# A change to a kernel

A Trainium2 kernel in raw Bass. Each change is traced through the code before it is run; then its result is given, and at the end why.

## The inputs

The reference program's inputs, by name, type and shape:

~~~text
x: float32 [8, 256, 512]
ctx_2048: float32 [8, 256, 512]
mask_BxS2_ff1: float32 [8, 256]
L0_xattn_Wq: float32 [512, 512]
L0_xattn_bq: float32 [512]
L0_xattn_Wk: float32 [512, 512]
L0_xattn_bk: float32 [512]
L0_xattn_Wv: float32 [512, 512]
L0_xattn_bv: float32 [512]
L0_xattn_Wqf: float32 [64, 32]
L0_xattn_Wkf: float32 [64, 32]
L0_xattn_Wo: float32 [512, 512]
L0_xattn_bo: float32 [512]
L0_ffn_w_gate: float32 [2048, 512]
L0_ffn_w_up: float32 [2048, 512]
L0_ffn_w_down: float32 [512, 2048]
L0_ffn_subln_weight: float32 [2048]
~~~

## The kernel

This version passes the check below. Parts that the changes do not touch are left out, as marked.

~~~python
from contextlib import ExitStack
from itertools import groupby
import numpy as np
import concourse.bass as bass
from concourse import mybir
from concourse.alu_op_type import AluOpType as ALU
ACT = mybir.ActivationFunctionType
F32 = mybir.dt.float32
F32R = mybir.dt.float32r
BF16 = mybir.dt.bfloat16
AX_X = mybir.AxisListType.X
P = 128
NB = 8
T = 256
H = 512
KC = H // P
NP = 8
FI = 2048
HF = FI // 2
VW = 66
VP = 68
NT = NB * T // P
WARM = 13
TERNARY_AFTER = ((2, "kv"), (3, "values"), (5, "values"))
Y_ON_DVE = tuple(range(32))
YK_ON_DVE = (30,)
YB_ON_ACT = (27, 28, 29, 31)
HIGH_BANKS = (27, 29, 31)
HALVED = (14, 15)
TAIL = "D9 G12.0:a Q0123 K MG12.0:b,G12.1,D10 S0 S1 G13.0 G13.1 G14.0 G14.1 G15.0 G15.1 B012345 D11 D12 D13 D14 D15"
MAGIC = 12582912.0
COST = {
    "pe": {"kT#.#.#.#": 0.1135, "v#.#.#.#": 0.2285, "kf#.#.#": 0.118, "kv#.#.#.#": 0.06, "qT#.#.#.#": 0.117, "qf#.#.#.#": 0.118,
           "pr#.#.#": 0.229, "at#.#.#": 0.0475, "G#.#": 0.2157, "G#.#.#.#": 0.2157, "U#.#": 0.2157, "U#.#.#.#": 0.2157, "D#.#": 0.2157,
           "oT#.#": 0.109, "xT#.#": 0.109},
    "act": {
        "R#": 0.91, "RR#": 0.96, "Wk.hi#": 0.54, "Wo.hi#": 0.96, "Wq.hi#": 0.96, "Wv.hi#": 0.54, "ctx#.hi#": 0.95, "feat.hi": 0.43,
        "fpad.hi": 0.33, "kT#.#.hi": 0.36, "kv#.#": 0.2, "kvh#.even": 0.33, "kvh#.odd": 0.34, "oT#.hi": 0.49,
        "qT#.#.copy": 0.36, "qT#.#.hi": 0.36, "qf#.#.hi": 0.48, "w#.#.abs": 1.91, "w#.#.fma": 1.99, "xT#.hi": 0.48, "xq#.m": 0.71,
        "yk#": 1.15, "zz#": 1.05,
    },
    "dve": {
        "Wk.lo#": 0.61, "Wo.lo#": 1.16, "Wq.lo#": 1.14, "Wv.lo#": 0.67, "Y#": 1.13, "Z#": 1.14, "am#": 0.6, "ctx#.lo#": 1.13,
        "dn#.#": 0.08, "feat.lo": 0.36, "fpad.lo": 0.34, "kT#.#.lo": 0.39, "kf#.#.rows": 0.67, "kvl#.even": 0.34, "kvl#.odd": 0.34,
        "ln#.#.agg": 0.09, "ln#.#.bst": 0.6, "oT#.lo": 0.6, "on#.#": 0.34, "qT#.#.lo": 0.39, "qf#.#.lo": 0.6, "rd#.#": 0.11, "sx#": 0.12,
        "sy#": 0.08, "v#.#.rows": 0.61, "w#.#.min": 1.14, "w#.#.tern": 0.6, "w#.mean": 0.06, "w#.scale": 0.14, "w#.sum": 0.07, "x#.#": 0.6,
        "xT#.lo": 0.6, "xm#": 0.46, "xn#": 0.46, "xq#.b": 0.33, "y#": 0.66, "y#.#": 0.39, "yb#": 0.6, "yk#": 0.72, "ym#": 1.13,
        "zeros": 0.24,
    },
    "pool": {
        "CW": 0.25, "Y#": 2.33, "c#": 0.22, "cc#": 0.1, "cm#": 0.03, "crs#": 0.18, "kk#": 0.1, "kvh#": 1.5, "kvl#": 1.52,
        "ln#.#.rstd": 0.53, "ln#.#.var": 0.1, "mx#": 0.29, "ones": 0.09, "rs#": 0.47, "so#": 0.16, "ss#": 0.11, "sx#": 0.25, "sxi#": 0.2,
        "syi#": 0.22, "ve#": 0.17, "xbo#": 1.44,
    },
}
LAND = {"xqT#": 2.5, "yqT#": 4.3, "yqT#.#": 3.2}
SLACK = 0.1
URGENT = {}
HOLDS = ("Y", "xbo", "kvh", "kvl")
HELD = ("kk", "kvl", "xn", "xm", "yb", "yk")
def kind(name):
    return "".join("#" if d else "".join(g) for d, g in groupby(name, str.isdigit))
class Plan:
    def __init__(self):
        self.steps = []
        self.index = {}
    def add(self, lane, name, cost, waits, fn, dma=None):
        waits = [w for w in waits if w]
        assert name not in self.index, name
        self.index[name] = len(self.steps)
        self.steps.append((lane, name, cost, waits, fn, dma))
        return name
# ... lines 73 to 78 left out
        for i, (lane, _, _, waits, _, _) in enumerate(self.steps):
# ... lines 80 to 95 left out
        before = list(missing)
# ... lines 97 to 157 left out
        at = {}
# ... lines 159 to 195 left out
        def sync(e):
            run("sp", e)
            e.wait_ge(dma_sems["out"], issued["out"])
        block.sync(sync)
def xattn_bitffn_kernel(nc, x_d, ctx_d, wk_d, wv_d, wq_d, wo_d, feat_d, small_d, bv_d, bo_d, g_d, wg_d, wu_d, wd_d, out_d):
    pl = Plan()
    add = pl.add
    dma_names = ["xqT0", "xqT1", "xqT2", "yqT0", "yqT1", "yqT2", "yqT3"] + [f"yqH{i}.{hh}" for i in HALVED for hh in range(2)]
    with ExitStack() as es:
        def sb(name, shape, dt):
            return es.enter_context(nc.sbuf_tensor(name, shape, dt))
        ps = es.enter_context(nc.psum_tensor("ps", [P, 8, 512], F32))
        small = sb("small", [P, 152], F32)
        eye, bq, bk, mask = small[:, 0:128], small[:, 128:132], small[:, 132:136], small[:, 136:152]
        kvc = sb("kvc", [P, NB, NP, 33], F32)
        cm = sb("cm", [P, 4], F32)
        wsum = sb("wsum", [P, 12], F32)
        wst = sb("wst", [P, 16], F32)
        st = sb("st", [P, 2, NT, 6], F32)
        mv = sb("mv", [P, 2, NT, 2], F32)
        lnv = sb("lnv", [P, 2, NT], F32)
        rstd = sb("rstd", [P, 2, NT], F32)
        tk = sb("tk", [P, 18, NT], F32)
        dn = sb("dn", [P, 2, 16], F32)
        rd = sb("rd", [P, 2, 16], F32)
        AM, SXI, SX, SX3, CC, C2, S0, S1, SS, VE, RS, CRS, M0, M1, MX, SYI, SO, KK = range(18)
        sy = sb("sy", [P, NT], F32)
        es.enter_context(nc.sbuf_tensor("pad352", [P, 88], F32, side="right"))
        fth = es.enter_context(nc.sbuf_tensor("fth", [P, 384], F32R, side="right"))
        ftl = es.enter_context(nc.sbuf_tensor("ftl", [P, 512], F32R, side="right"))
        with ExitStack() as queries:
            wqh = queries.enter_context(nc.sbuf_tensor("wqh", [P, KC, H], F32R, side="right"))
            wql = queries.enter_context(nc.sbuf_tensor("wql", [P, KC, H], F32R, side="right"))
        yqTq = es.enter_context(nc.sbuf_tensor("yqTq", [P, 16, P], BF16, side="right"))
        es.enter_context(nc.sbuf_tensor("kept", [P, 3072], F32, side="right"))
        woh = sb("woh", [P, KC, H], F32R)
        wol = sb("wol", [P, KC, H], F32R)
        qoh = sb("qoh", [P, 1024], F32R)
        qol = sb("qol", [P, 1024], F32R)
        tern = [sb(n, [P, 4 * FI], BF16) for n in ("tg", "tu", "td")]
        g_b = sb("g_b", [P, FI], F32)
        bo_b = sb("bo_b", [P, H], F32)
        xs = sb("xs", [P, NT, H], F32)
        xn = sb("xn", [P, 2, H], F32)
        top = es.enter_context(ExitStack())
        aph = top.enter_context(nc.sbuf_tensor("aph", [P, 2048], F32R))
        apl = top.enter_context(nc.sbuf_tensor("apl", [P, 2048], F32R))
        with ExitStack() as early:
            def sbk(name, shape, dt):
                return early.enter_context(nc.sbuf_tensor(name, shape, dt))
# ... lines 246 to 248 left out
            wkl = sbk("wkl", [P, KC, H], F32R)
            kp = sbk("kp", [P, 2, 1024], F32)
            vt = sbk("vt", [P, 4, NP, VP], F32)
            fpd = sbk("fpd", [P, 256], F32R)
            bv_b = bo_b
            fraw = kp[:, 0, 0:640]
        def sbt(name, shape, dt):
            return top.enter_context(nc.sbuf_tensor(name, shape, dt))
        kvh = sbt("kvh", [P, NP, VW], F32R)
        kvl = sbt("kvl", [P, NP, VW], F32R)
        qy = sbt("qy", [P, 1024], F32R)
        rb = sbt("rb", [P, HF], F32)
        zb = sbt("zb", [P, 3, HF], F32)
# ... lines 262 to 270 left out
        LATE = NT - 3
# ... lines 272 to 274 left out
        def zbuf(u):
            z = zuser[u]
            before = [w for w in range(u) if zuser[w] == z]
            return zbe[:, :] if z == 3 else zb[:, z, :], before[-1] if before else None
        def yqT(i):
            return yqTq[:, :, :] if i == NT - 1 else yqTe[:, i - LATE, :, :] if i in (LATE, LATE + 1) else yqT2[:, i % 2, :, :]
        def f32(ap):
            return ap.bitcast(F32)
        def dma(name, mb, waits, out, in_, sem):
            if sem not in dma_names:
                dma_names.append(sem)
            return add("sp", name, 2.9 * mb, waits, lambda e: e.dma_start(out, in_), sem)
        def mm(name, cost, waits, out, lhsT, rhs, start, stop):
            return add("pe", name, cost, waits, lambda e: e.matmul(out, lhsT, rhs, start=start, stop=stop))
        def act(name, cost, waits, out, in_, func, **kw):
            return add("act", name, cost, waits, lambda e: e.activation(out, in_, func, **kw))
        def tt(lane, name, cost, waits, out, a, b, op):
            return add(lane, name, cost, waits, lambda e: e.tensor_tensor(out, a, b, op))
        def ts(lane, name, cost, waits, out, a, s1, s2, op0, op1):
            return add(lane, name, cost, waits, lambda e: e.tensor_scalar(out, a, s1, s2, op0, op1))
        def stt(name, cost, waits, out, a, s, b, op0, op1):
            return add("dve", name, cost, waits, lambda e: e.scalar_tensor_tensor(out, a, s, b, op0, op1))
        def recip(name, cost, waits, out, a):
            return add("dve", name, cost, waits, lambda e: e.reciprocal(out, a))
        def products(tag, cost, waits, out, left, right, first=True, last=True):
            (lh, ll), (rh, rl) = left, right
            mm(tag + ".0", cost, waits, out, lh, rh, first, False)
            mm(tag + ".1", cost, [], out, lh, rl, False, False)
            return mm(tag + ".2", cost, [], out, ll, rh, False, last)
# ... lines 304 to 308 left out
        slot_user = [[], [], [], []]
        def load_slot(name, s, src):
            return dma(name, 1.0, slot_user[s], slot[s], src, f"slot{s}")
        def split(tag, s, n, hi, lo, loads, war=()):
            w = FI // n
            slot_user[s] = []
            for h in range(n):
                c = slice(w * h, w * h + w)
                waits = [loads[h % len(loads)], *war]
                hh = act(f"{tag}.hi{h}", 0.06 + w * 8.7e-4, waits, hi[:, c], slot[s][:, c], ACT.Copy)
                slot_user[s].append(tt("dve", f"{tag}.lo{h}", 0.07 + w * 1.04e-3, [hh] + waits, lo[:, c], slot[s][:, c], f32(hi[:, c]), ALU.subtract))
            return slot_user[s]
        def flat(t):
            return t[:, :, :].rearrange("p a b -> p (a b)")
        bank_user = {b: [] for b in range(8)}
        listed = []
        turn = [0]
        end1 = "at1.7.2"
        def ctx_load(b, n=1):
            w = KC * T // n
            for h in range(n):
                c = slice(w * h, w * h + w)
                dma(f"ctx{b}.in{h}", 0.5 / n, ctx_lo[b - 2] if b > 1 else [], craw[:, b % 2, c], ctx_d[b][:, c], f"ctx{b % 2}.{h}")
        def ctx_split(b, n=1):
            war = [f"v{b - 2}.1.3.2"] if b > 1 else []
            w = KC * T // n
            ctx_lo[b] = []
            for h in range(n):
                o = slice(w * h, w * h + w)
                c = slice(1024 * (b % 2) + w * h, 1024 * (b % 2) + w * h + w)
                act(f"ctx{b}.hi{h}", 0.06 + w * 8.7e-4, [f"ctx{b}.in{h}"] + war, aph[:, c], craw[:, b % 2, o], ACT.Copy)
                ctx_lo[b].append(tt("dve", f"ctx{b}.lo{h}", 0.07 + w * 1.04e-3, [f"ctx{b}.in{h}", f"ctx{b}.hi{h}"] + war, apl[:, c], craw[:, b % 2, o], f32(aph[:, c]), ALU.subtract))
        ctx_lo = {}
        cw = [slice(H * c, H * c + H) for c in range(KC)]
        def load_piece(c):
            dma(f"Wk.in{c}", 0.25, [], slot[0][:, cw[c]], wk_d[:, cw[c]], f"Wk{c}")
        def load_values(c):
            dma(f"Wv.in{c}", 0.25, [], slot[1][:, cw[c]], wv_d[:, cw[c]], f"Wv{c}")
        ctx_load(0, 4)
        for c in range(KC):
            load_piece(c)
        dma("small", 0.1, [], small[:, :], small_d, "small")
        dma("feat", 0.25, [], fraw, feat_d, "feat")
        for c in range(KC):
            load_values(c)
        dma("bv", 0.25, [], bv_b[:, :], bv_d, "bv")
        ctx_load(1)
        load_slot("Wq", 2, wq_d)
        ctx_split(0, 4)
        Wk_lo = split("Wk", 0, KC, flat(wkh), flat(wkl), [f"Wk.in{c}" for c in range(KC)])
        act("feat.hi", 0.52, ["feat"], fth[:, :], fraw[:, 0:384], ACT.Copy)
        act("fpad.hi", 0.4, ["feat"], fpd[:, :], fraw[:, 384:640], ACT.Copy)
        tt("dve", "fpad.lo", 0.4, ["fpad.hi"], ftl[:, 256:512], fraw[:, 384:640], f32(fpd[:, :]), ALU.subtract)
        tt("dve", "feat.lo", 0.4, ["feat.hi"], ftl[:, 0:256], fraw[:, 0:256], f32(fth[:, 0:256]), ALU.subtract)
        Wv_lo = split("Wv", 1, KC, flat(woh), flat(wol), [f"Wv.in{c}" for c in range(KC)])
        Wq_lo = split("Wq", 2, 2, flat(wqh), flat(wql), ["Wq"])
        dma("g", 1.0, [], g_b[:, :], g_d, "g")
        raw_d = [wg_d, wu_d, wd_d]
        chunk_slot = [3, 0, 1, 2]
        def ternary_load(w):
            for c in range(4):
                s = chunk_slot[c]
                ld = load_slot(f"w{w}.{c}", s, raw_d[w][:, c * 2048:c * 2048 + 2048])
                act(f"w{w}.{c}.abs", 1.85, [ld], tern[w][:, c * 2048:c * 2048 + 2048], slot[s], ACT.Abs, accum_out=wsum[:, 4 * w + c:4 * w + c + 1])
        def ternary(w):
            q = 4 * w
            add("dve", f"w{w}.sum", 0.07, [f"w{w}.{c}.abs" for c in range(4)],
                lambda e: e.tensor_reduce(wst[:, q:q + 1], wsum[:, q:q + 4], AX_X, ALU.add))
            total = ps[:, 6, 511:512]
            mm(f"w{w}.all", 0.25, [f"w{w}.sum", "ones"] + bank_user[6], total, wst[:, q:q + 1].broadcast_to((P, P)), vt[:, 0, 0, 32:33], True, True)
            bank_user[6] = [ts("dve", f"w{w}.mean", 0.1, [f"w{w}.all"], wst[:, q + 2:q + 3], total, 1.0 / (FI * H), 1e-5, ALU.mult, ALU.max)]
            recip(f"w{w}.scale", 0.07, [f"w{w}.mean"], wst[:, q + 3:q + 4], wst[:, q + 2:q + 3])
            for c in range(4):
                s = chunk_slot[c]
                t = tern[w][:, c * 2048:c * 2048 + 2048]
                act(f"w{w}.{c}.fma", 1.95, [f"w{w}.scale", f"w{w}.{c}.abs", "cm0"], slot[s], slot[s], ACT.Identity, scale=wst[:, q + 3:q + 4], bias=cm[:, 0:1])
                ts("dve", f"w{w}.{c}.min", 1.13, [f"w{w}.{c}.fma"], t, slot[s], MAGIC, 1.0, ALU.subtract, ALU.min)
                slot_user[s] = [f"w{w}.{c}.min"]
                add("dve", f"w{w}.{c}.tern", 0.6, [f"w{w}.{c}.min"], lambda e, t=t: e.tensor_scalar(t, t, -1.0, None, ALU.max))
        def means(b, stage):
            if (b, stage) in TERNARY_AFTER:
                w = TERNARY_AFTER.index((b, stage))
                ternary(w)
                if w < 2:
                    ternary_load(w + 1)
        Mg, Mu, Md = wst[:, 2:3], wst[:, 6:7], wst[:, 10:11]
        CW = wst[:, 12:13]
        def biased(tag, oqs, outs, k, bias, copy=None):
            for oq, src in zip(oqs, outs):
                act(f"{tag}.{oq}.hi", 0.4, [k, "small"], qoh[:, T * oq:T * oq + T], src, ACT.Identity, bias=bias[:, oq:oq + 1])
                if copy is not None:
                    act(f"{tag}.{oq}.copy", 0.4, [k, "small"], copy[:, T * oq:T * oq + T], src, ACT.Identity, bias=bias[:, oq:oq + 1])
            los = []
            copies = [f"{tag}.{oq}.copy" for oq in oqs] if copy is not None else []
            for oq, src in zip(oqs, outs):
                qs = slice(T * oq, T * oq + T)
                los.append(stt(f"{tag}.{oq}.lo", 0.4, [f"{tag}.{oqs[-1]}.hi", f"{tag}.{oq}.hi", k, "small"] + copies, qol[:, qs], src, bias[:, oq:oq + 1], f32(qoh[:, qs]), ALU.add, ALU.subtract))
            return los
        def keys(b):
            c0 = 1024 * (b % 2)
            first = b == 0
            banks = (0, 1, 2, 3) if first else (2, 2, 3, 3) if b % 2 else (0, 0, 1, 1)
            order = [(oq, kc) for kc in range(1, KC) for oq in range(4)] if first else [(oq, kc) for oq in range(4) for kc in range(KC)]
            outs = [ps[:, banks[oq], 256 * (0 if first else oq % 2):256 * (0 if first else oq % 2) + 256] for oq in range(4)]
            if first:
                for z, waits in enumerate((["ctx0.hi0", "Wk.hi0"], [ctx_lo[0][0]], [Wk_lo[0]])):
                    for oq in range(4):
                        ws = slice(P * oq, P * oq + P)
                        left, right = (wkl if z == 2 else wkh)[:, 0, ws], (apl if z == 1 else aph)[:, c0:c0 + T]
                        mm(f"kT0.{oq}.0.{z}", 0.12, waits if oq == 0 else [], outs[oq], left, right, z == 0, False)
            for oq, kc in order:
                waits = [ctx_lo[b][kc * len(ctx_lo[b]) // KC], Wk_lo[kc]]
                if kc == 0 and oq % 2 == 0:
                    waits += bank_user[banks[oq]]
                ws = slice(P * oq, P * oq + P)
                cs = slice(c0 + T * kc, c0 + T * kc + T)
                k = products(f"kT{b}.{oq}.{kc}", 0.12, waits, outs[oq], (wkh[:, kc, ws], wkl[:, kc, ws]), (aph[:, cs], apl[:, cs]), kc == 0, kc == KC - 1)
                if kc == KC - 1 and (first or oq % 2):
                    oqs = (oq,) if first else (oq - 1, oq)
                    bank_user[banks[oq]] = biased(f"kT{b}", oqs, [outs[z] for z in oqs], k, bk)
        def values(b, t):
            c0 = 1024 * (b % 2)
            out = ps[:, 4 + t, :]
            calls = []
            for kc in range(KC):
                cs = slice(c0 + T * kc + P * t, c0 + T * kc + P * t + P)
                for z in range(3):
                    def call(kc=kc, cs=cs, z=z):
                        waits = [Wv_lo[kc]] + ctx_lo[b] + (bank_user[4 + t] if kc == z == 0 else [])
                        left, right = apl if z == 2 else aph, wol if z == 1 else woh
                        last = kc == KC - 1 and z == 2
                        k = mm(f"v{b}.{t}.{kc}.{z}", 0.23, waits, out, left[:, cs], right[:, kc, :], kc == z == 0, last)
                        if last:
                            dst = vt[:, (2 * b + t) % 4, :, :].rearrange("p a (c d) -> p a c d", c=2)[:, :, :, 0:32]
                            src = out.rearrange("p (a c d) -> p a c d", a=NP, c=2)
                            bvv = bv_b[:, :].rearrange("p (a c d) -> p a c d", a=NP, c=2)
                            bank_user[4 + t] = [tt("dve", f"v{b}.{t}.rows", 0.62, [k, "bv", "ones"], dst, src, bvv, ALU.add)]
                    calls.append(call)
            return calls
        def features(b):
            for t in range(2):
                for hf in range(2):
                    bank = (2 - 2 * t if b % 2 == 0 else 2 * t) + hf
                    for q in (2 * hf, 2 * hf + 1):
                        out = ps[:, bank, 256 * (q % 2):256 * (q % 2) + 256]
                        i = 2 * b + t
                        waits = [f"kT{b}.{q}.lo", "feat.lo"] + (bank_user[bank] if q % 2 == 0 else [])
                        qs = slice(T * q + P * t, T * q + P * t + P)
                        k = products(f"kf{i}.{q}", 0.118, waits, out, (qoh[:, qs], qol[:, qs]), (fth[:, 0:256], ftl[:, 0:256]))
                    bank_user[bank] = [ts("dve", f"kf{i}.{hf}.rows", 0.66, [k, "small", "fpad.lo"], kp[:, t, 512 * hf:512 * hf + 512], ps[:, bank, :], 0.0, mask[:, i:i + 1], ALU.max, ALU.mult)]
        def kv(b):
            calls = []
            for half in range(2):
                for pr in range(4 * half, 4 * half + 4):
                    for t in range(2):
                        for hd in range(2):
                            def call(half=half, pr=pr, t=t, hd=hd):
                                i = 2 * b + t
                                waits = [f"kf{i}.{half}.rows", f"v{b}.{t}.rows"] + (bank_user[6 + half] if pr % 4 == t == hd == 0 else [])
                                rows = slice(64 * hd, 64 * hd + 64)
                                out = ps[rows, 6 + half, 33 * (pr % 4):33 * (pr % 4) + 33]
                                left, right = kp[:, t, P * pr + 64 * hd:P * pr + 64 * hd + 64], vt[:, i % 4, pr, 33 * hd:33 * hd + 33]
                                k = add("pe", f"kv{b}.{pr}.{t}.{hd}", 0.06, waits, lambda e: e.matmul(out, left, right, start=t == 0, stop=t == 1, tile_position=(0, 64 * hd)))
                                if pr % 4 == 3 and t == hd == 1:
                                    src = ps[:, 6 + half, 0:132].rearrange("p (c d) -> p c d", c=4)
                                    bank_user[6 + half] = [act(f"kv{b}.{half}", 0.3, [f"kv{b}.{pr}.{t}.0", k], kvc[:, b, 4 * half:4 * half + 4, :], src, ACT.Copy)]
                            calls.append(call)
            return calls
        def bank():
            if listed:
                return listed.pop(0)
            turn[0] += 1
            return 4 + (turn[0] - 1) % 4
        def ln_stats(w, i, ready):
            add("dve", f"ln{w}.{i}.bst", 0.61, ready, lambda e: e.bn_stats(st[:, w, i, :], xs[:, i, :]))
            add("dve", f"ln{w}.{i}.agg", 0.08, [f"ln{w}.{i}.bst"], lambda e: e.bn_aggr(mv[:, w, i, :], st[:, w, i, :]))
            ts("pool", f"ln{w}.{i}.var", 0.25, [f"ln{w}.{i}.agg"], lnv[:, w, i:i + 1], mv[:, w, i, 1:2], 1.0, 1e-5, ALU.mult, ALU.add)
            return tt("pool", f"ln{w}.{i}.rstd", 0.47, [f"ln{w}.{i}.var", "cm1"], rstd[:, w, i:i + 1], lnv[:, w, i:i + 1], cm[:, 1:2], ALU.pow)
        def ln1(a):
            for t in range(2):
                i = 2 * a + t
                r = ln_stats(0, i, [f"x{a}"])
                war = [f"oT{i - 2}.3"] if a else [f"warm{WARM - 1}"]
                ts("dve", f"xn{i}", 0.34, [r, f"ln0.{i}.agg"] + war, xn[:, t, :], xs[:, i, :], mv[:, 0, i, 0:1], rstd[:, 0, i:i + 1], ALU.subtract, ALU.mult)
        def transposes(tag, t, waits):
            b = bank()
            for kc in range(KC):
                out, src = ps[:, b, P * kc:P * kc + P], xn[:, t, P * kc:P * kc + P]
                add("pe", f"{tag}.{kc}", 0.11, (waits + bank_user[b] + ["small"]) if kc == 0 else [], lambda e, out=out, src=src: e.transpose(out, src, eye))
            return b, f"{tag}.3"
        def s1(a, t):
            i = 2 * a + t
            b, k = transposes(f"xT{i}", t, [f"xn{i}"])
            src = ps[:, b, :].rearrange("p (a c) -> p a c", a=KC)
            def cols(z):
                return z[:, 0:1024].rearrange("p (a c) -> p a c", a=KC)[:, :, P * t:P * t + P]
            act(f"xT{i}.hi", 0.5, [k], cols(aph), src, ACT.Copy)
            bank_user[b] = [tt("dve", f"xT{i}.lo", 0.62, [k, f"xT{i}.hi"], cols(apl), src, f32(cols(aph)), ALU.subtract)]
        def s2(a, halves=range(2)):
            for o2 in halves:
                b = bank()
                for oq in (2 * o2, 2 * o2 + 1):
                    out = ps[:, b, 256 * (oq % 2):256 * (oq % 2) + 256]
                    ws = slice(P * oq, P * oq + P)
                    for kc in range(KC):
                        waits = []
                        if kc == 0:
                            waits = Wq_lo + [f"xT{2 * a}.lo", f"xT{2 * a + 1}.lo"] + (bank_user[b] if oq % 2 == 0 else [])
                        cs = slice(T * kc, T * kc + T)
                        k = products(f"qT{a}.{oq}.{kc}", 0.1077, waits, out, (wqh[:, kc, ws], wql[:, kc, ws]), (aph[:, cs], apl[:, cs]), kc == 0, kc == KC - 1)
                bank_user[b] = biased(f"qT{a}", (2 * o2, 2 * o2 + 1), [ps[:, b, 0:256], ps[:, b, 256:512]], k, bq, qy if a > 1 else None)
                if a > 1:
                    qs = slice(512 * o2, 512 * o2 + 512)
                    dma(f"qx{a}.{o2}", 0.125, bank_user[b], f32(qoh[64:128, qs]), f32(qol[0:64, qs]), f"qx{o2}")
                    dma(f"qy{a}.{o2}", 0.125, bank_user[b], f32(qy[0:64, qs]), f32(qol[64:128, qs]), f"qy{o2}")
        def features_of(a):
            return (flat(wkh), flat(wkl)) if a == 0 else (aph[:, :], apl[:, :])
        def s3(a, quads=range(4)):
            fh, fl = features_of(a)
            for q in quads:
                b = bank()
                for hf in range(2):
                    out = ps[:, b, 256 * hf:256 * hf + 256]
                    one = slice(P * hf, P * hf + P)
                    qs = slice(T * q, T * q + T)
                    war = bank_user[b] if hf == 0 else []
                    if a < 2:
                        k = products(f"qf{a}.{q}.{hf}", 0.1077, [f"qT{a}.{q}.lo"] + war, out, (fpd[:, one], ftl[:, 256 + P * hf:384 + P * hf]), (qoh[:, qs], qol[:, qs]))
                    else:
                        both = qy if hf else qoh
                        mm(f"qf{a}.{q}.{hf}.0", 0.1077, [f"qx{a}.{q // 2}", f"qy{a}.{q // 2}"] + war, out, fth[:, 256:384], both[:, qs], True, False)
                        k = mm(f"qf{a}.{q}.{hf}.1", 0.1077, [], out, ftl[:, 256 + P * hf:384 + P * hf], both[:, qs], False, True)
                cs = slice(512 * q, 512 * q + 512)
                act(f"qf{a}.{q}.hi", 0.5, [k], fh[:, cs], ps[:, b, :], ACT.Relu)
                bank_user[b] = [stt(f"qf{a}.{q}.lo", 0.62, [k, f"qf{a}.{q}.hi"], fl[:, cs], ps[:, b, :], 0.0, f32(fh[:, cs]), ALU.max, ALU.subtract)]
        def kv_blocks(a):
            war = [f"at{2 * a - 1}.7.2"] if a else []
            for nm, r, c in (("even", 0, 0), ("odd", 64, 33)):
                src = kvc[r:r + 64, a, :, :]
                hi, lo = kvh[r:r + 64, :, c:c + 33], kvl[r:r + 64, :, c:c + 33]
                act(f"kvh{a}.{nm}", 0.4, [f"kv{a}.0", f"kv{a}.1", "kvh0"] + war, hi, src, ACT.Copy)
                tt("dve", f"kvl{a}.{nm}", 0.35, [f"kvh{a}.{nm}", "kvl0"] + war, lo, src, f32(hi), ALU.subtract)
        def s4(a, t, cost=0.032):
            i = 2 * a + t
            calls = []
            for half in range(2):
                def first(half=half):
                    return bank()
                cell = {}
                for p4 in range(4):
                    pr = 4 * half + p4
                    cs = slice(T * pr + P * t, T * pr + P * t + P)
                    for z in range(3):
                        def call(half=half, pr=pr, p4=p4, z=z, cs=cs, cell=cell):
                            waits = []
                            if p4 == 0 and z == 0:
                                cell["b"] = bank()
                                waits = bank_user[cell["b"]] + [f"kvl{a}.even", f"kvl{a}.odd"]
                            if z == 0 and pr % 2 == 0:
                                waits = waits + [f"qf{a}.{pr // 2}.lo"]
                            b = cell["b"]
                            out = ps[:, b, VP * p4:VP * p4 + VW]
                            left = features_of(a)[z == 2]
                            right = kvl if z == 1 else kvh
                            mm(f"at{i}.{pr}.{z}", cost, waits, out, left[:, cs], right[:, pr, :], z == 0, z == 2)
                            if p4 == 3 and z == 2:
                                rows(half, b, f"at{i}.{pr}.{z}")
                        calls.append(call)
            def rows(half, b, k):
                src = ps[:, b, 0:4 * VP].rearrange("p (c d) -> p c d", c=4)
                d = slice(8 * half, 8 * half + 8)
                den = dn[:, t, d].rearrange("p (c d) -> p c d", c=4)
                add("dve", f"dn{i}.{half}", 0.08, [k], lambda e: e.tensor_scalar(den, src[:, :, 32:34], 1e-8, None, ALU.add))
                recip(f"rd{i}.{half}", 0.12, [f"dn{i}.{half}"], rd[:, t, d], dn[:, t, d])
                dst = xn[:, t, 256 * half:256 * half + 256].rearrange("p (c d e) -> p c d e", c=4, d=2)
                num = src.rearrange("p c (d e) -> p c d e", d=2)[:, :, :, 0:32]
                sc = rd[:, t, d].rearrange("p (c d) -> p c d", c=4).unsqueeze(3).broadcast_to((P, 4, 2, 32))
                bank_user[b] = [tt("dve", f"on{i}.{half}", 0.35, [k, f"rd{i}.{half}"], dst, num, sc, ALU.mult)]
            return calls
        def s5(a, t):
            i = 2 * a + t
            tt("pool", f"xbo{i}", 1.23, [f"xn{i}", "bo"], xs[:, i, :], xs[:, i, :], bo_b[:, :], ALU.add)
            b, k = transposes(f"oT{i}", t, [f"on{i}.0", f"on{i}.1"])
            cs = slice(512 * t, 512 * t + 512)
            act(f"oT{i}.hi", 0.5, [k], qoh[:, cs], ps[:, b, :], ACT.Copy)
            bank_user[b] = [tt("dve", f"oT{i}.lo", 0.62, [k, f"oT{i}.hi"], qol[:, cs], ps[:, b, :], f32(qoh[:, cs]), ALU.subtract)]
        def col(k, i):
            return tk[:, k, i:i + 1]
        def s6(a, t):
            i = 2 * a + t
            b = bank()
            for kc in range(KC):
                cs = slice(512 * t + P * kc, 512 * t + P * kc + P)
                waits = [f"oT{i}.lo"] + Wo_lo + bank_user[b] if kc == 0 else []
                k = products(f"pr{i}.{kc}", 0.2138, waits, ps[:, b, :], (qoh[:, cs], qol[:, cs]), (woh[:, kc, :], wol[:, kc, :]), kc == 0, kc == KC - 1)
            bank_user[b] = [tt("dve", f"x1.{i}", 0.62, [k, f"xbo{i}"], xs[:, i, :], ps[:, b, :], xs[:, i, :], ALU.add)]
            r = ln_stats(1, i, [f"x1.{i}"])
# ... lines 606 to 618 left out
        def gate_up(i, h):
            calls = []
            base = 4 if 2 * i + h in HIGH_BANKS else 0
            for w, nm, b0 in ((0, "G", base), (1, "U", base + 2)):
                for kc in range(KC):
                    for n in range(2):
                        def call(w=w, nm=nm, b0=b0, kc=kc, n=n):
                            waits = []
                            if kc == 0 and n == 0:
                                waits = bank_user[b0] + bank_user[b0 + 1] + [f"xqT{i}"] + [f"w{w}.{c}.tern" for c in range(4)]
                            o = FI * kc + HF * h + 512 * n
                            last = kc == KC - 1 and n == 1
                            name = f"{nm}{i}.{h}" if last else f"{nm}{i}.{h}.{kc}.{n}"
                            mm(name, 0.2138, waits, ps[:, b0 + n, :], xqT[:, i % 3, kc, :], tern[w][:, o:o + 512], kc == 0, kc == KC - 1)
                            if last:
                                gate_rows() if nm == "G" else up_rows()
# ... lines 635 to 640 left out
            def gate_rows():
                g = ps[:, base:base + 2, :].rearrange("p a b -> p (a b)")
                act(f"R{u}", 0.95, [f"G{i}.{h}", r_war], r_[:, :], g, ACT.Relu)
                bank_user[base] = bank_user[base + 1] = [f"R{u}"]
                act(f"RR{u}", 0.97, [f"R{u}"], r_[:, :], r_[:, :], ACT.Square)
            def up_rows():
                war = [f"yb{z_before}"] if z_before is not None else [end1, f"at{NT - 1}.7.2"] if u == 27 else [end1]
                bank_user[base + 2] = bank_user[base + 3] = [tt("dve", f"Z{u}", 1.15, [f"U{i}.{h}", f"RR{u}"] + war, zs, ps[:, base + 2:base + 4, :].rearrange("p a b -> p (a b)"), r_[:, :], ALU.mult)]
                quick = u in Y_ON_DVE
                act(f"zz{u}", 1.07, [f"Z{u}"], r_[:, :], zs, ACT.Square, accum_out=col(S0 + h, i))
                tt("dve" if quick else "pool", f"Y{u}", 1.15 if quick else 2.3, [f"Z{u}", f"zz{u}", "g"], zs, zs, g_b[:, HF * h:HF * h + HF], ALU.mult)
                add("dve", f"ym{u}", 1.15, [f"Y{u}"], lambda e: e.tensor_reduce(col(M0 + h, i), zs, AX_X, ALU.max, apply_absolute_value=True))
                if h:
                    quantize()
# ... lines 655 to 686 left out
        def down(i):
# ... lines 688 to 691 left out
            for j, c in [(j, c) for js in (range(0, 8), range(8, 16)) for c in range(n) for j in js]:
                def call(j=j, c=c):
                    waits = []
                    if j == 0:
                        cell[c] = bank()
                        waits = [f"yqT{i}.0" if i in HALVED else f"yqT{i}"] + [f"w2.{z}.tern" for z in range(4)] + bank_user[cell[c]]
                    if j == 8 and i in HALVED:
                        waits = [f"yqT{i}.1"]
                    b = cell[c]
                    k = mm(f"D{i}.{j}" if c == n - 1 else f"D{i}.{j}.{c}", 0.2138 / n, waits, ps[:, b, 0:w], yqT(i)[:, j, :], tern[2][:, 512 * j + w * c:512 * j + w * c + w], j == 0, j == 15)
                    if j == 15:
                        cs = slice(w * c, w * c + w)
                        tag = f"{i}" if n == 1 else f"{i}.{c}"
                        bank_user[b] = [stt(f"y{tag}", 0.7 / n, [k, f"so{i}", f"ln1.{i}.bst", f"xm{i}"], xs[:, i, cs], ps[:, b, 0:w], col(SO, i), xs[:, i, cs], ALU.mult, ALU.add)]
                        dma(f"out{tag}", 0.25 / n, [f"y{tag}"], out_d[i // 2, :, i % 2, cs], xs[:, i, cs], "out")
                calls.append(call)
            return calls
        def mix(main, side, lag=0, end=0):
            side = list(side)
            left, room = len(side), len(main) - lag - end
            for n, call in enumerate(main):
                call()
                k = n - lag + 1
                while side and k > 0 and left - len(side) < (left * k + room - 1) // room:
                    side.pop(0)()
            for call in side:
                call()
# ... lines 719 to 722 left out
        ternary_load(0)
        last = NB - 1
        for b in range(NB):
            keys(b)
            if b == last:
                break
            if b:
                mix(kv(b - 1), [])
            means(b, "kv")
            if b >= 1:
                ctx_load(b + 1)
# ... lines 734 to 740 left out
            if b == 5:
                ts("pool", "CW", 0.3, ["w0.mean", "w1.mean"], CW, Mg, Mg, Mu, ALU.mult, ALU.mult)
                load_slot("Wo", 3, wo_d)
                for n in range(6):
                    dma(f"x{n}", 0.5, slot_user[n // 2], xs[:, 2 * n:2 * n + 2, :], x_d[n], f"x{n}")
            if b == 5:
                ln1(0)
        add("pool", "kvh0", 0.5, ctx_lo[last], lambda e: e.memset(f32(kvh[:, :, :]), 0.0))
        add("pool", "kvl0", 0.5, ctx_lo[last], lambda e: e.memset(f32(kvl[:, :, :]), 0.0))
        listed += [4, 5, 0, 1]
        mix(kv(last - 1), [])
        s1(0, 0)
        s1(0, 1)
        kv_blocks(0)
        features(last)
        s2(0)
        listed += [2, 3, 0, 1]
        s3(0, (0, 1))
        main = values(last, 0) + values(last, 1)
        mix(main[:6], [])
        s3(0, (2, 3))
        listed += [2, 3, 0, 1]
        mix(main[6:], s4(0, 0, 0.1) + s4(0, 1, 0.1), 4)
        left = kv(last)
        mix(left[:16], [])
        dma("bo", 0.25, [f"v{last}.0.rows", f"v{last}.1.rows"], bo_b[:, :], bo_d, "bo")
        Wo_lo = split("Wo", 3, 2, flat(woh), flat(wol), ["Wo"], [f"v{last}.1.3.2"])
        for n in range(6, NB):
            dma(f"x{n}", 0.5, slot_user[n // 2], xs[:, 2 * n:2 * n + 2, :], x_d[n], f"x{n}")
        listed += [4, 5, 6, 7, 4, 5, 6, 7]
        s5(0, 0)
        s5(0, 1)
        mix(left[16:], [])
        ln1(1)
        s6(0, 0)
# ... lines 776 to 779 left out
        kv_blocks(1)
        for p in range(NB - 2):
            a, n = p + 1, p + 2
            early = (0, 1) if p == 0 else ()
# ... lines 784 to 786 left out
            if p:
                kv_blocks(a)
            side = s4(a, 0) + s4(a, 1)
            side.insert(36, lambda: s5(a, 0))
            main = gate_up(2 * p, 1) + (down(2 * p - 1) if 0 < p < NB - 3 else []) + gate_up(2 * p + 1, 0) + gate_up(2 * p + 1, 1)
# ... lines 792 to 803 left out
        def part(word):
            word, _, z = word.partition(":")
            if z != "b":
                rest[word] = gate_up(int(word[1:3]), int(word[4])) if word[0] == "G" else down(int(word[1:]))
            return rest[word][:8] if z == "a" else rest[word][8:] if z == "b" else rest[word]
# ... lines 809 to 825 left out
        sems = {lane: es.enter_context(nc.semaphore(f"s_{lane}")) for lane in ("pe", "act", "dve", "pool", "sp")}
        dma_sems = {n: es.enter_context(nc.semaphore(f"q_{n}")) for n in dma_names}
        with nc.Block() as block:
            pl.emit(nc, block, sems, dma_sems)
_INS = ["x", "ctx", "wk", "wv", "wq", "wo", "feat", "small", "bv", "bo", "g", "wg", "wu", "wd"]
def kernel(**inputs):
# ... lines 832 to 835 left out
    a = {k: _np.asarray(v) for k, v in inputs.items()}
    def rows(w, k):
        return w.T.reshape(k, P, -1).transpose(1, 0, 2).reshape(P, -1)
    def wide(v):
        return _np.broadcast_to(v, (P, v.size))
    def cols(v):
        return v.reshape(-1, P).T
    feat = _np.zeros((P, 640), _np.float32)
# ... lines 844 to 847 left out
    small = _np.concatenate([_np.eye(P, dtype=_np.float32), cols(a["L0_xattn_bq"]), cols(a["L0_xattn_bk"]), cols(a["mask_BxS2_ff1"].reshape(-1))], 1)
# ... lines 849 to 859 left out
    for name in _INS:
        v = _np.ascontiguousarray(laid[name])
        arrays[f"in_{name}_dram"] = v
        args.append(nc.dram_tensor(f"in_{name}_dram", v.shape, _mybir.dt.from_np(v.dtype), kind="ExternalInput").ap())
    args.append(nc.dram_tensor("out_0_dram", (NB, P, 2, H), _mybir.dt.float32, kind="ExternalOutput").ap())
# ... lines 865 to 868 left out
~~~

## The check

Each version is built for the chip and then run in the instruction-level simulator with its race detector on. The run must end, and the outputs must be finite and agree with the reference within bounds. A version can fail by a data race, a semaphore race, a deadlock, NaN or inf, wrong values, a read of memory that it has not written, or a refusal by the build. The simulator fills memory that was never written with NaN and refuses most reads of bytes that still belong to an earlier tile. The race detector takes semaphore waits and drains, with what follows from them, as order. Queue order serves between TensorE's matmuls and transposes, except in the row-tile case below; on another engine it does not order a compute instruction's write after an earlier compute instruction's read, whatever the distance. It also counts as data races, when nothing orders them, two engines on one PSUM bank and 32-partition quadrant, reads included; two matmuls from different row tiles of one tiling mode into one bank and quadrant; and two Pool instructions in which different Q7 cores both read or both write the same 16 partitions, the cores being counted from each operand's start partition. A wait on an engine's compute instruction covers its earlier compute instructions. Most reads of SBUF or PSUM bytes last written under another tensor's name are refused, padding included.

## Change 1, to the kernel above

~~~diff
--- before.py
+++ after.py
@@ -30,18 +30,18 @@
 TAIL = "D9 G12.0:a Q0123 K MG12.0:b,G12.1,D10 S0 S1 G13.0 G13.1 G14.0 G14.1 G15.0 G15.1 B012345 D11 D12 D13 D14 D15"
 MAGIC = 12582912.0
 COST = {
-    "pe": {"kT#.#.#.#": 0.1135, "v#.#.#.#": 0.2285, "kf#.#.#": 0.118, "kv#.#.#.#": 0.06, "qT#.#.#.#": 0.117, "qf#.#.#.#": 0.118,
+    "pe": {"kT#.#.#.#": 0.1135, "v#.#.#.#": 0.2285, "kf#.#.#": 0.055, "kv#.#.#.#": 0.06, "qT#.#.#.#": 0.117, "qf#.#.#.#": 0.118,
            "pr#.#.#": 0.229, "at#.#.#": 0.0475, "G#.#": 0.2157, "G#.#.#.#": 0.2157, "U#.#": 0.2157, "U#.#.#.#": 0.2157, "D#.#": 0.2157,
            "oT#.#": 0.109, "xT#.#": 0.109},
     "act": {
         "R#": 0.91, "RR#": 0.96, "Wk.hi#": 0.54, "Wo.hi#": 0.96, "Wq.hi#": 0.96, "Wv.hi#": 0.54, "ctx#.hi#": 0.95, "feat.hi": 0.43,
-        "fpad.hi": 0.33, "kT#.#.hi": 0.36, "kv#.#": 0.2, "kvh#.even": 0.33, "kvh#.odd": 0.34, "oT#.hi": 0.49,
+        "fpad.hi": 0.33, "kT#.#.all": 0.36, "feat.raw": 0.33, "kv#.#": 0.2, "kvh#.even": 0.33, "kvh#.odd": 0.34, "oT#.hi": 0.49,
         "qT#.#.copy": 0.36, "qT#.#.hi": 0.36, "qf#.#.hi": 0.48, "w#.#.abs": 1.91, "w#.#.fma": 1.99, "xT#.hi": 0.48, "xq#.m": 0.71,
         "yk#": 1.15, "zz#": 1.05,
     },
     "dve": {
         "Wk.lo#": 0.61, "Wo.lo#": 1.16, "Wq.lo#": 1.14, "Wv.lo#": 0.67, "Y#": 1.13, "Z#": 1.14, "am#": 0.6, "ctx#.lo#": 1.13,
-        "dn#.#": 0.08, "feat.lo": 0.36, "fpad.lo": 0.34, "kT#.#.lo": 0.39, "kf#.#.rows": 0.67, "kvl#.even": 0.34, "kvl#.odd": 0.34,
+        "dn#.#": 0.08, "fpad.lo": 0.34, "kf#.#.rows": 0.39, "kvl#.even": 0.34, "kvl#.odd": 0.34,
         "ln#.#.agg": 0.09, "ln#.#.bst": 0.6, "oT#.lo": 0.6, "on#.#": 0.34, "qT#.#.lo": 0.39, "qf#.#.lo": 0.6, "rd#.#": 0.11, "sx#": 0.12,
         "sy#": 0.08, "v#.#.rows": 0.61, "w#.#.min": 1.14, "w#.#.tern": 0.6, "w#.mean": 0.06, "w#.scale": 0.14, "w#.sum": 0.07, "x#.#": 0.6,
         "xT#.lo": 0.6, "xm#": 0.46, "xn#": 0.46, "xq#.b": 0.33, "y#": 0.66, "y#.#": 0.39, "yb#": 0.6, "yk#": 0.72, "ym#": 1.13,
@@ -221,7 +221,8 @@
         AM, SXI, SX, SX3, CC, C2, S0, S1, SS, VE, RS, CRS, M0, M1, MX, SYI, SO, KK = range(18)
         sy = sb("sy", [P, NT], F32)
         es.enter_context(nc.sbuf_tensor("pad352", [P, 88], F32, side="right"))
-        fth = es.enter_context(nc.sbuf_tensor("fth", [P, 384], F32R, side="right"))
+        fkr = es.enter_context(nc.sbuf_tensor("fkr", [P, 256], F32, side="right"))
+        fth = es.enter_context(nc.sbuf_tensor("fth", [P, 128], F32R, side="right"))
         ftl = es.enter_context(nc.sbuf_tensor("ftl", [P, 512], F32R, side="right"))
         with ExitStack() as queries:
             wqh = queries.enter_context(nc.sbuf_tensor("wqh", [P, KC, H], F32R, side="right"))
@@ -230,6 +231,8 @@
         es.enter_context(nc.sbuf_tensor("kept", [P, 3072], F32, side="right"))
         woh = sb("woh", [P, KC, H], F32R)
         wol = sb("wol", [P, KC, H], F32R)
+        with ExitStack() as keys_place:
+            kT = keys_place.enter_context(nc.sbuf_tensor("kT", [P, 1024], F32))
         qoh = sb("qoh", [P, 1024], F32R)
         qol = sb("qol", [P, 1024], F32R)
         tern = [sb(n, [P, 4 * FI], BF16) for n in ("tg", "tu", "td")]
@@ -356,10 +359,10 @@
         load_slot("Wq", 2, wq_d)
         ctx_split(0, 4)
         Wk_lo = split("Wk", 0, KC, flat(wkh), flat(wkl), [f"Wk.in{c}" for c in range(KC)])
-        act("feat.hi", 0.52, ["feat"], fth[:, :], fraw[:, 0:384], ACT.Copy)
+        act("feat.raw", 0.43, ["feat"], fkr[:, :], fraw[:, 0:256], ACT.Copy)
+        act("feat.hi", 0.3, ["feat"], fth[:, :], fraw[:, 256:384], ACT.Copy)
         act("fpad.hi", 0.4, ["feat"], fpd[:, :], fraw[:, 384:640], ACT.Copy)
         tt("dve", "fpad.lo", 0.4, ["fpad.hi"], ftl[:, 256:512], fraw[:, 384:640], f32(fpd[:, :]), ALU.subtract)
-        tt("dve", "feat.lo", 0.4, ["feat.hi"], ftl[:, 0:256], fraw[:, 0:256], f32(fth[:, 0:256]), ALU.subtract)
         Wv_lo = split("Wv", 1, KC, flat(woh), flat(wol), [f"Wv.in{c}" for c in range(KC)])
         Wq_lo = split("Wq", 2, 2, flat(wqh), flat(wql), ["Wq"])
         dma("g", 1.0, [], g_b[:, :], g_d, "g")
@@ -370,13 +373,13 @@
                 s = chunk_slot[c]
                 ld = load_slot(f"w{w}.{c}", s, raw_d[w][:, c * 2048:c * 2048 + 2048])
                 act(f"w{w}.{c}.abs", 1.85, [ld], tern[w][:, c * 2048:c * 2048 + 2048], slot[s], ACT.Abs, accum_out=wsum[:, 4 * w + c:4 * w + c + 1])
-        def ternary(w):
+        def ternary(w, b):
             q = 4 * w
             add("dve", f"w{w}.sum", 0.07, [f"w{w}.{c}.abs" for c in range(4)],
                 lambda e: e.tensor_reduce(wst[:, q:q + 1], wsum[:, q:q + 4], AX_X, ALU.add))
-            total = ps[:, 6, 511:512]
-            mm(f"w{w}.all", 0.25, [f"w{w}.sum", "ones"] + bank_user[6], total, wst[:, q:q + 1].broadcast_to((P, P)), vt[:, 0, 0, 32:33], True, True)
-            bank_user[6] = [ts("dve", f"w{w}.mean", 0.1, [f"w{w}.all"], wst[:, q + 2:q + 3], total, 1.0 / (FI * H), 1e-5, ALU.mult, ALU.max)]
+            total = ps[:, b, 511:512]
+            mm(f"w{w}.all", 0.25, [f"w{w}.sum", "ones"] + bank_user[b], total, wst[:, q:q + 1].broadcast_to((P, P)), vt[:, 0, 0, 32:33], True, True)
+            bank_user[b] = [ts("dve", f"w{w}.mean", 0.1, [f"w{w}.all"], wst[:, q + 2:q + 3], total, 1.0 / (FI * H), 1e-5, ALU.mult, ALU.max)]
             recip(f"w{w}.scale", 0.07, [f"w{w}.mean"], wst[:, q + 3:q + 4], wst[:, q + 2:q + 3])
             for c in range(4):
                 s = chunk_slot[c]
@@ -388,7 +391,7 @@
         def means(b, stage):
             if (b, stage) in TERNARY_AFTER:
                 w = TERNARY_AFTER.index((b, stage))
-                ternary(w)
+                ternary(w, 2 if stage == "kv" else 6)
                 if w < 2:
                     ternary_load(w + 1)
         Mg, Mu, Md = wst[:, 2:3], wst[:, 6:7], wst[:, 10:11]
@@ -407,7 +410,7 @@
         def keys(b):
             c0 = 1024 * (b % 2)
             first = b == 0
-            banks = (0, 1, 2, 3) if first else (2, 2, 3, 3) if b % 2 else (0, 0, 1, 1)
+            banks = (0, 1, 2, 3) if first else (6, 6, 7, 7)
             order = [(oq, kc) for kc in range(1, KC) for oq in range(4)] if first else [(oq, kc) for oq in range(4) for kc in range(KC)]
             outs = [ps[:, banks[oq], 256 * (0 if first else oq % 2):256 * (0 if first else oq % 2) + 256] for oq in range(4)]
             if first:
@@ -425,7 +428,7 @@
                 k = products(f"kT{b}.{oq}.{kc}", 0.12, waits, outs[oq], (wkh[:, kc, ws], wkl[:, kc, ws]), (aph[:, cs], apl[:, cs]), kc == 0, kc == KC - 1)
                 if kc == KC - 1 and (first or oq % 2):
                     oqs = (oq,) if first else (oq - 1, oq)
-                    bank_user[banks[oq]] = biased(f"kT{b}", oqs, [outs[z] for z in oqs], k, bk)
+                    bank_user[banks[oq]] = [act(f"kT{b}.{z}.all", 0.4, [k, "small"], kT[:, T * z:T * z + T], outs[z], ACT.Identity, bias=bk[:, z:z + 1]) for z in oqs]
         def values(b, t):
             c0 = 1024 * (b % 2)
             out = ps[:, 4 + t, :]
@@ -447,31 +450,37 @@
             return calls
         def features(b):
             for t in range(2):
-                for hf in range(2):
-                    bank = (2 - 2 * t if b % 2 == 0 else 2 * t) + hf
-                    for q in (2 * hf, 2 * hf + 1):
-                        out = ps[:, bank, 256 * (q % 2):256 * (q % 2) + 256]
-                        i = 2 * b + t
-                        waits = [f"kT{b}.{q}.lo", "feat.lo"] + (bank_user[bank] if q % 2 == 0 else [])
-                        qs = slice(T * q + P * t, T * q + P * t + P)
-                        k = products(f"kf{i}.{q}", 0.118, waits, out, (qoh[:, qs], qol[:, qs]), (fth[:, 0:256], ftl[:, 0:256]))
-                    bank_user[bank] = [ts("dve", f"kf{i}.{hf}.rows", 0.66, [k, "small", "fpad.lo"], kp[:, t, 512 * hf:512 * hf + 512], ps[:, bank, :], 0.0, mask[:, i:i + 1], ALU.max, ALU.mult)]
+                i = 2 * b + t
+                for q in range(4):
+                    for r in range(4):
+                        waits = [f"kT{b}.{q}.all", "feat.raw"] + (bank_user[r] if t == q == 0 else [])
+                        o = T * q + P * t
+                        left, right = kT[32 * r:32 * r + 32, o:o + P], fkr[32 * r:32 * r + 32, 64 * r:64 * r + 64]
+                        out = ps[:, r, 256 * t + 64 * q:256 * t + 64 * q + 64]
+                        add("pe", f"kf{i}.{q}.{r}", 0.055, waits, lambda e, out=out, left=left, right=right, at=(32 * r, 0): e.matmul(out, left, right, start=True, stop=True, tile_position=at))
+                for r in range(4):
+                    dst = kp[:, t, :].rearrange("p (q r f) -> p r q f", q=4, r=4)[:, r]
+                    src = ps[:, r, 256 * t:256 * t + 256].rearrange("p (q f) -> p q f", q=4)
+                    ready = [f"kf{i}.3.{r}", "small", "feat.raw", "feat.hi", "fpad.lo"]
+                    rows = [ts("dve", f"kf{i}.{r}.rows", 0.4, ready, dst, src, 0.0, mask[:, i:i + 1], ALU.max, ALU.mult)]
+                    bank_user[r] = bank_user[r] + rows if t else rows
         def kv(b):
             calls = []
+            base = 6 if b == NB - 1 else 0
             for half in range(2):
                 for pr in range(4 * half, 4 * half + 4):
                     for t in range(2):
                         for hd in range(2):
                             def call(half=half, pr=pr, t=t, hd=hd):
                                 i = 2 * b + t
-                                waits = [f"kf{i}.{half}.rows", f"v{b}.{t}.rows"] + (bank_user[6 + half] if pr % 4 == t == hd == 0 else [])
+                                waits = [f"kf{i}.{r}.rows" for r in range(4)] + [f"v{b}.{t}.rows"] + (bank_user[base + half] if pr % 4 == t == hd == 0 else [])
                                 rows = slice(64 * hd, 64 * hd + 64)
-                                out = ps[rows, 6 + half, 33 * (pr % 4):33 * (pr % 4) + 33]
+                                out = ps[rows, base + half, 33 * (pr % 4):33 * (pr % 4) + 33]
                                 left, right = kp[:, t, P * pr + 64 * hd:P * pr + 64 * hd + 64], vt[:, i % 4, pr, 33 * hd:33 * hd + 33]
                                 k = add("pe", f"kv{b}.{pr}.{t}.{hd}", 0.06, waits, lambda e: e.matmul(out, left, right, start=t == 0, stop=t == 1, tile_position=(0, 64 * hd)))
                                 if pr % 4 == 3 and t == hd == 1:
-                                    src = ps[:, 6 + half, 0:132].rearrange("p (c d) -> p c d", c=4)
-                                    bank_user[6 + half] = [act(f"kv{b}.{half}", 0.3, [f"kv{b}.{pr}.{t}.0", k], kvc[:, b, 4 * half:4 * half + 4, :], src, ACT.Copy)]
+                                    src = ps[:, base + half, 0:132].rearrange("p (c d) -> p c d", c=4)
+                                    bank_user[base + half] = [act(f"kv{b}.{half}", 0.3, [f"kv{b}.{pr}.{t}.0", k], kvc[:, b, 4 * half:4 * half + 4, :], src, ACT.Copy)]
                             calls.append(call)
             return calls
         def bank():
@@ -536,7 +545,7 @@
                         k = products(f"qf{a}.{q}.{hf}", 0.1077, [f"qT{a}.{q}.lo"] + war, out, (fpd[:, one], ftl[:, 256 + P * hf:384 + P * hf]), (qoh[:, qs], qol[:, qs]))
                     else:
                         both = qy if hf else qoh
-                        mm(f"qf{a}.{q}.{hf}.0", 0.1077, [f"qx{a}.{q // 2}", f"qy{a}.{q // 2}"] + war, out, fth[:, 256:384], both[:, qs], True, False)
+                        mm(f"qf{a}.{q}.{hf}.0", 0.1077, [f"qx{a}.{q // 2}", f"qy{a}.{q // 2}"] + war, out, fth[:, :], both[:, qs], True, False)
                         k = mm(f"qf{a}.{q}.{hf}.1", 0.1077, [], out, ftl[:, 256 + P * hf:384 + P * hf], both[:, qs], False, True)
                 cs = slice(512 * q, 512 * q + 512)
                 act(f"qf{a}.{q}.hi", 0.5, [k], fh[:, cs], ps[:, b, :], ACT.Relu)
@@ -747,19 +756,19 @@
                 ln1(0)
         add("pool", "kvh0", 0.5, ctx_lo[last], lambda e: e.memset(f32(kvh[:, :, :]), 0.0))
         add("pool", "kvl0", 0.5, ctx_lo[last], lambda e: e.memset(f32(kvl[:, :, :]), 0.0))
-        listed += [4, 5, 0, 1]
+        listed += [4, 5, 6, 7]
         mix(kv(last - 1), [])
         s1(0, 0)
         s1(0, 1)
         kv_blocks(0)
         features(last)
         s2(0)
-        listed += [2, 3, 0, 1]
+        listed += [0, 1, 2, 3]
         s3(0, (0, 1))
         main = values(last, 0) + values(last, 1)
         mix(main[:6], [])
         s3(0, (2, 3))
-        listed += [2, 3, 0, 1]
+        listed += [0, 1, 2, 3]
         mix(main[6:], s4(0, 0, 0.1) + s4(0, 1, 0.1), 4)
         left = kv(last)
         mix(left[:16], [])
~~~

### Trace

1. The diff, hunk by hunk.
- COST: new kinds `kT#.#.all` and `feat.raw`, cheaper `kf`; scheduling only.
- `fth` [128,384] becomes `fkr` F32 [128,256] plus `fth` F32R [128,128]; the total is unchanged.
- `kT` F32 [128,1024] is opened and closed just before `qoh`.
- `feat.raw` copies `fraw[:, 0:256]` to `fkr`; `feat.hi` copies 256:384 to `fth`; `feat.lo` is removed.
- `ternary(w, b)`: the total goes to bank 2 for stage "kv", otherwise bank 6.
- `keys`: banks (6,6,7,7) for b>0; evacuation is one ACT per `oq` into `kT`.
- `features`: 32-row-tiled fp32 matmuls into bank r, columns `256*t + 64*q`; four DVE evacuations per t.
- `kv`: banks 0,1, or 6,7 for the last b.
- `s3` reads `fth[:, :]`; the `listed` banks change.

2. Row tiles. Matmul `kf{i}.{q}.{r}` has `tile_position=(32*r, 0)`, both operands start at partition `32*r`, and the output is `ps[:, r, ...]`, 128 partitions from 0. Do two row tiles share a bank? No: row tile r writes only bank r. The operand starts match the tile position, as the Trainium skill's page "TensorE: Matmul & The Clock Gate" requires. Each matmul has `start=True, stop=True`, so clearing the bank's bits harms no open group. Both operands are F32, 128 and 64 columns wide.

3. Bank occupancy in the old `features`. With `bank = (2 - 2*t if b % 2 == 0 else 2*t) + hf`, b=0 gives t=0 banks 2,3 and t=1 banks 0,1. Each (t, hf) had its own bank, so the DVE read of one bank never met PE writes for the other t.

4. Bank occupancy in the new `features`, b=0.
- t=0, i=0: 16 matmuls; bank r receives columns 0:64, 64:128, 128:192, 192:256.
- DVE `kf0.{r}.rows` reads `ps[:, r, 0:256]` after `kf0.3.{r}`, on all four quadrants.
- t=1, i=1: 16 matmuls; bank r receives columns 256:320 up to 448:512, on all 128 partitions.
- DVE `kf1.{r}.rows` reads `ps[:, r, 256:512]`.

The t=0 read and the t=1 writes therefore fall in the same bank and the same quadrants.

5. Do the t=1 matmuls wait for the t=0 read? Their waits are `[f"kT{b}.{q}.all", "feat.raw"] + (bank_user[r] if t == q == 0 else [])`. For t=1 the condition is false. `kf1.0.0` waits only on `kT0.0.all` and `feat.raw`, both ACT steps already met by `kf0.0.0`. `kT0.0.all` waits on `k` and `small`, and `feat.raw` waits on `feat`, so neither follows from a DVE `rows` step. No printed line puts `kf1.*` after `kf0.*.rows`.

6. Does the t=0 read wait for the t=1 writes instead? `ready = [f"kf{i}.3.{r}", "small", "feat.raw", "feat.hi", "fpad.lo"]` with i=0 names `kf0.3.r`. That covers the PE instructions up to it and no `kf1` matmul. The line `bank_user[r] = bank_user[r] + rows if t else rows` records the read for later users only, since t=1 never consults it.

7. Can the queue order close the gap? `emit` is partly left out, so the placement on the PE queue is not traced. To be ordered, the last t=1 write to bank r, `kf1.3.r`, would need a PE instruction ahead of the first t=1 write that waits on a DVE step at or after `kf0.r.rows`, or the read would have to fall behind a DVE wait on a later PE step. The `kf1` matmuls are ready the moment `kf0.3.3` is issued and cost 0.055 each, about 0.9 in all. `kf0.0.rows` becomes ready at `kf0.3.0` and costs 0.39. The natural order has DVE reading bank 0 while PE writes `kf1.q.0`. The Trainium skill's page "PSUM — Partial Sum Buffer" states that a TensorE write and a VectorE read on one bank and quadrant collide even at disjoint columns, and the check counts this as a data race. The pattern repeats at b=3 (i=6,7) and at b=7 (i=14,15), four banks each time. An accidental ordering would have to hold in all 32 pairs.

8. Layout of `kp`. `dst` is `p (q r f) -> p r q f` at index r, so the column is `256*q + 64*r + f`. The old product gave column `256*q + c` with c in 0:256 from a 128-row contraction against `feat[:, 0:256]`. The new one equals it if that block is block-diagonal with 32×64 blocks, which the head size of 32 suggests. The lines that fill `feat` are left out. `kv` now waits on all four `rows`, which every 64-column slice needs at most.

9. `kT` and `qoh`. `kT` is released before `qoh` is opened, so the two may share 4096 bytes per partition under two names. `kT{b}.{z}.all` writes all 1024 columns before `kf` reads them through the named wait. `qT0.0.hi` writes `qoh` after its PE `k`; `s2(0)` is traced after `features(last)`, so with PE in that order the wait on `k` covers the `kf15` reads. Later reads of `qoh` follow writes under that name. If the bytes are not shared, growth is 4 KiB; the total cannot be formed from the printed lines.

10. Rewrite of `kT` at b+1. `kT1.0.all` waits on the PE step `kT1.1.3.2`, which covers the `kf0` and `kf1` reads provided PE issues them earlier. Those matmuls wait on nothing from `features`: bank 6's `bank_user` is empty at b=1. The order thus depends on PE queue placement, a possible second race of lower rank.

11. Removed `feat.lo`. It read `fraw`, which lies in `kp[:, 0, 0:640]`. The remaining readers are `feat.raw`, `feat.hi`, `fpad.hi` and `fpad.lo`. `ready` names three of them, and `fpad.lo` waits on `fpad.hi`, so the first overwrite of `kp` is ordered. `ftl[:, 0:256]` is now never written, and `s3` reads only from column 256 upward. `fth[:, :]` is written by `feat.hi`, which precedes the DVE `rows` steps that lead to `s3`.

12. Other banks. `kv(b-1)` enters banks 0 and 1 with `bank_user[base + half]`, which lists both `rows` of the last user; its own waits on `rows` also put full-array matmuls behind the row-tiled ones. `ternary(0, 2)` and `ternary(w, 6)` wait on `bank_user[b]` and update it. `features` at t=q=0 waits on `bank_user[r]`, which for banks 0 and 1 includes the `kv` copy from b=1 on. In the tail `s1` takes 4,5 and `s2(0)` takes 6,7, each through `bank_user`; `kv(last)` then uses 6,7 behind the `qT0` lo steps. In `keys`, both ACT reads of a bank wait on `k`, the last matmul into it.

13. Weighing. Steps 5 to 7 show a DVE read and PE writes on one bank and quadrant with no wait in either direction, first at b=0 between `kf0.0.rows` and `kf1.q.0`. This comes earlier and is more certain than the `kT` rewrite of step 10 or any question on values. No build refusal follows from the printed operands. The forecast is a data race reported as a PSUM bank conflict in `features(0)`.

Verdict before the run: it fails with a data race (chance of passing: 6 in 100).

### Result

The version failed with a data race.

~~~text
PsumBankConflict: PSUM bank conflict (core 0): DVE READ(ps) and the earlier PE WRITE(ps) both use PSUM bank 0, partitions 0-31, and nothing orders them: the earlier instruction is PE instruction #114 and engine DVE is only synchronized with PE instructions through #98.
Prior Instruction I-180 :  PE Matmult out=[dt.float32@ps_set+448:[[4096, 128], [1, 64]]] in=[dt.float32@fkr_set:[[256, 32], [1, 64]], dt.float32@kT_set+896:[[1024, 32], [1, 128]]] start_tensor_calc=True stop_tensor_calc=True tile_size=(32, 128) tile_position=(0, 0)  update:S[s_pe]++1
Current Instruction I-4230 : DVE TensorScalarPtr wait:S[s_dve]>=15 out=[dt.float32@kp_set:[[2048, 128], [256, 4], [1, 64]]] in=[dt.float32@ps_set:[[4096, 128], [1, 256]], 0, dt.float32@small_set+136:[[152, 128], [1, 1]]] op0=AluOpType.max reverse0=False op1=AluOpType.mult reverse1=False apply_transpose=False is_tensor_scalar_addr=False is_scalar_tensor_tensor=False is_tensor_tensor_scan=False negate_second_output=False  update:S[s_dve]++1
~~~

## Trying a fix

Steps 5 to 7 found it: DVE `kf0.0.rows`, synchronized through PE #98 (`kf0.3.0`), meets the write of PE #114 (`kf1.3.0`, offset 448) in bank 0. Each bank's `rows` need its last `kf` of both t; waiting there, not on PE, adds no PE wait.

~~~diff
--- before.py
+++ after.py
@@ -459,8 +459,10 @@
                         out = ps[:, r, 256 * t + 64 * q:256 * t + 64 * q + 64]
                         add("pe", f"kf{i}.{q}.{r}", 0.055, waits, lambda e, out=out, left=left, right=right, at=(32 * r, 0): e.matmul(out, left, right, start=True, stop=True, tile_position=at))
+            for t in range(2):
+                i = 2 * b + t
                 for r in range(4):
                     dst = kp[:, t, :].rearrange("p (q r f) -> p r q f", q=4, r=4)[:, r]
                     src = ps[:, r, 256 * t:256 * t + 256].rearrange("p (q f) -> p q f", q=4)
-                    ready = [f"kf{i}.3.{r}", "small", "feat.raw", "feat.hi", "fpad.lo"]
+                    ready = [f"kf{2 * b + 1}.3.{r}", "small", "feat.raw", "feat.hi", "fpad.lo"]
                     rows = [ts("dve", f"kf{i}.{r}.rows", 0.4, ready, dst, src, 0.0, mask[:, i:i + 1], ALU.max, ALU.mult)]
                     bank_user[r] = bank_user[r] + rows if t else rows
~~~

Every `rows` step now waits on `kf{2 * b + 1}.3.{r}`, the last write to bank r in that call, for every b. Later users still receive both reads through `bank_user[r]`, and no cycle arises because `kf` waits on no `rows` of its own call. No bytes are added. The rewrite of `kT` at the next b still rests on PE order, which the numbers 98 and 114 fit. Values rest on left-out feature lines. Chance of passing: 82 in 100.

The patched version passed the check.

The run confirms the patch, which was not run on a chip: it cures the fault, as each `rows` step now follows its bank's last `kf` write in the call. It gives up starting the t=0 evacuation before the t=1 matmuls have written that bank. The try's "which the numbers 98 and 114 fit" proves too little: both belong to `features(0)`, so they do not show that `keys(2)` and the later `keys` calls stand behind the `features` call before them on the PE queue.

## Why change 1 failed

By the check's rule, a PE write and a DVE read on one bank and quadrant need an order, disjoint columns or not. The old kernel gave each (t, hf) its own bank and read it after that bank's last matmul `k`.

A chip would likely be harmed too (not run): the Trainium skill's page "PSUM — Partial Sum Buffer" reports an error status and mostly wrong read data for such an overlap.

The trace in hindsight. The forecast was right; steps 4 to 6 decided it and hold. One remark in step 12 is false: it calls the `kv` matmuls full-array, but `tile_position=(0, 64 * hd)` and the 64-partition output `ps[rows, ...]` make them column tiles of 64 columns over all 128 rows. The forecast does not rest on it.

Steps 7, 9 and 10 rested on queue placement in the left-out `emit`, and step 8 on the left-out `feat` lines. The patched version keeps all those lines: the `feat` layout gives values within bounds, the `kT`/`qoh` naming is accepted, and the `kT` rewrite of step 10, still without a named wait on the `kf` reads, was not reported under that schedule.

To carry over. When a change packs several matmul outputs into one PSUM bank, check that every two accesses by different engines to the same bank and 32-partition quadrant, reads included, are ordered by waits or by what follows from them, whatever their columns. Either order serves: the read after the matmul, or the matmul after the read.
